# A change to a kernel

A Trainium2 kernel in raw Bass. Each change is traced through the code before it is run; then its result is given, and at the end why.

## The inputs

From the reference program:

~~~python
kernel_name = 'mk_flamingo_gated_d4_seqx_r8_b0d937'
~~~

The reference program's inputs, by name, type and shape:

~~~text
x: float32 [4, 256, 256]
ctx_1024: float32 [4, 256, 128]
g_xattn: float32 [4]
g_ffn: float32 [4]
L0_xattn_in_proj_w: float32 [256, 128]
L0_xattn_conv_w: float32 [256, 4]
L0_xattn_conv_b: float32 [256]
L0_xattn_x_proj_w: float32 [40, 256]
L0_xattn_dt_proj_w: float32 [256, 8]
L0_xattn_dt_proj_b: float32 [256]
L0_xattn_A_log: float32 [256, 16]
L0_xattn_D: float32 [256]
L0_ffn_w_gate: float32 [1024, 256]
L0_ffn_w_up: float32 [1024, 256]
L0_ffn_w_down: float32 [256, 1024]
L1_xattn_Wq: float32 [256, 2048]
L1_xattn_Wk: float32 [128, 2048]
L1_xattn_Wv: float32 [128, 2048]
L1_xattn_Wo: float32 [2048, 256]
L1_xattn_gq: float32 [128]
L1_xattn_gk: float32 [128]
L1_ffn_gate_w: float32 [16, 256]
L1_ffn_expert_gate_up: float32 [16, 352, 256]
L1_ffn_expert_down: float32 [16, 256, 176]
L1_ffn_shared_gate_up: float32 [1408, 256]
L1_ffn_shared_down: float32 [256, 704]
L1_ffn_shared_gate_vec: float32 [1, 256]
L2_xattn_Wq: float32 [128, 128]
L2_xattn_bq: float32 [128]
L2_xattn_Wk: float32 [128, 128]
L2_xattn_bk: float32 [128]
L2_ffn_W1: float32 [1024, 256]
L2_ffn_W2: float32 [256, 1024]
L2_ffn_W3: float32 [1024, 256]
L3_xattn_Wq: float32 [128, 128]
L3_xattn_bq: float32 [128]
L3_xattn_Wk: float32 [128, 128]
L3_xattn_bk: float32 [128]
L3_ffn_gate_weight: float32 [8, 256]
L3_ffn_gate_up_weights: float32 [8, 352, 256]
L3_ffn_down_weights: float32 [8, 256, 176]
L3_ffn_shared_gate_up: float32 [704, 256]
L3_ffn_shared_down: float32 [256, 352]
~~~

## The kernel

This version passes the check below. Parts that the changes do not touch are left out, as marked.

~~~python
def flamingo_kernel(nc, dram, out):
    import concourse.bass as bass
    from concourse import mybir
    from contextlib import ExitStack
    f32, bf16, f32r = mybir.dt.float32, mybir.dt.bfloat16, mybir.dt.float32r
    ALU, ACT = mybir.AluOpType, mybir.ActivationFunctionType
    AX = mybir.AxisListType.X
    P = 128
    DM, TOK, HALF = 256, 1024, 512
    NT, TH = TOK // P, HALF // P
    KC = DM // P
    NS = 16
    HEADS = 16
    HEADS2 = 2 * HEADS
    I0, I2 = 1024, 1024
    E1, F1, TOP1 = 16, 176, 4
    E3, F3, TOP3 = 8, 176, 2
    I1, I3 = 20 * F1, 10 * F3
    NJ = {1: -(-I1 // P), 2: I2 // P, 3: -(-I3 // P)}
    GU, WJ = 2 * KC * P, 2 * KC * P + DM
    J1A = 10
    J3S = 2 * F3 // P
# ... lines 23 to 25 left out
    at = {"fixed": -(-nc.sbuf_base // 64) * 64}
    limit = nc.sbuf_usable_end
    def place(region, name, shape, dt=f32):
        size = 2 if dt == bf16 else 4
        for n in shape[1:]:
            size *= n
        size = -(-size // 64) * 64
        t = nc.alloc_sbuf_tensor_at(name, shape, dt, offset=at[region])
        at[region] += size
        assert at[region] <= limit, (name, at[region], limit)
        return t
# ... lines 37 to 48 left out
    ident = place("fixed", "ident_f", [P, P])
    identb = place("fixed", "ident_b", [P, P], bf16)
# ... lines 51 to 75 left out
    f2w = place("A2", "f2_w", [P, NJ[2], WJ])
    attT = {l: place("A2", f"att_T{l}", [P, KC, 2, HALF]) for l in (2, 3)}
    at["WM"] = at["A2"] - 2 * KC * 4 * HALF
    wmix = place("WM", "w2_mix", [P, 2, DM])
    at["AW2"], at["AW3"] = at["A2"] - 2 * KC * 4 * HALF - 2 * P * 4, at["A2"] - 2 * P * 4
# ... lines 81 to 93 stand in the diff
    u1 = place("Bm", "m_u1", [P, 2, HALF])
    dlt1 = place("Bm", "m_delta1", [P, 2, HALF])
    at["Bf"] = at["Bm"]
# ... lines 97 to 154 left out
    assert at["B1a"] <= at["B1"]
    sg = [place("W2", f"f_silu{i}", [P, HALF]) for i in range(2)]
    hh, hl = ([place("W2", f"f_h_{n}{i}", [P, HALF], f32r) for i in range(2)] for n in ("hi", "lo"))
    wgh, wgl = ([place("W2", f"f_wgu_{n}{i}", [P, GU], f32r) for i in range(2)] for n in ("hi", "lo"))
# ... lines 159 to 169 stand in the diff
    aP = place("W2", "am_P", [P, DM])
    am = place("W2", "am_cols", [P, 8])
    aqk = [place("W2", f"am_{n}", [P, HALF]) for n in "qk"]
# ... lines 173 to 177 left out
    ps = stack.enter_context(nc.psum_tensor("psum", [P, 8, 512], f32))
    psb = ps[:, :, :].bitcast(bf16)
    sems = {}
    def S(name):
        if name not in sems:
            sems[name] = stack.enter_context(nc.semaphore(name))
        return sems[name]
    LOADS = [
        ("ctxT", ctxT, 0, "ctx"), ("m_in", m_in, 0, "ctx"), ("small", small, 0, "small"),
        ("x", x, 0, "x"), ("m_xw", m_xw, 0, "ssm"), ("m_dtw", m_dtw, 0, "ssm"),
        ("sel_bc", sel_bc, 0, "sel_bc"),
        ("ident", ident, 0, "ident"), ("w0raw", w0raw, 0, "w0"), ("wvT0", wvT, 0, "value"), ("wo0", wo, 0, "value"),
# ... lines 190 to 199 stand in the diff
    SPLIT_AT = NT - 4
    KEY_BANKS = (4, 2, 3, 7)
# ... lines 202 to 209 left out
    def loaded(eng, *names):
        for n in names:
            group, count = load_count[n]
            eng.wait_ge(S("ld_" + group), count)
    def chain(eng, sem):
        n = [0]
        def link(ins):
            n[0] += 1
            ins.then_inc(S(sem), 1)
            eng.wait_ge(S(sem), n[0])
# ... lines 220 to 228 left out
    G0 = {1: 0, 2: 2 * NJ[1], 3: 2 * (NJ[1] + NJ[2])}
    FT = [(l, h, 2 * (l - 1) + h, j) for l in (1, 2, 3) for h in range(2) for j in range(NJ[l])]
    FN = len(FT)
    FIRST = [G0[l] + h * NJ[l] for l in (1, 2, 3) for h in range(2)] + [FN]
    WEIGHTED = [l == 1 or (l == 3 and j >= J3S) for l, h, q, j in FT]
    ROUTED = [sum(WEIGHTED[:g]) for g in range(FN + 1)]
    beside = {}
    def put(place_, *what):
# ... lines 237 to 243 stand in the diff
                                    ("aT", l, h, 0), ("aT", l, h, 1), ("apply", l, h, 0), ("apply", l, h, 1))):
            put(p, *what)
    def put_map(p, l):
        for s_ in range(14):
            put(p, "map", l, s_)
            if 2 <= s_ % 7 < 6:
                put(p + 1, "map_norm", l, s_)
# ... lines 251 to 257 stand in the diff
        put(p, "mix", 2 * n)
    for n, p in enumerate((44, 48, 52, P1, P1 + 6, P1 + 10, P1 + 14, P1 + 19)):
        put(p, "butterfly", n)
    put_norm(2, 0, P1 + 30, P1 + 33, P1 + 35, P1 + 37)
    put_map(P1 + 12, 3)
    put_attention(2, 1, P2 + 2, P2 + 3, P2 + 5, P2 + 6, P2 + 7, P2 + 8, P2 + 9)
# ... lines 264 to 275 stand in the diff
            return f1a[:, j, :] if j < J1A else f1b[:, j - J1A, :]
        return (f2w if l == 2 else f3w)[:, j, :]
    block = stack.enter_context(nc.Block())
# ... lines 279 to 299 stand in the diff
        sp.wait_ge(S("stored"), 32)
    @block.tensor
    def _(pe):
        mm = nc.tensor.matmul
# ... lines 304 to 313 left out
        def ssm(k):
# ... lines 315 to 332 left out
            def broadcast_B(g):
                if g:
                    pe.wait_ge(S("m_Bcopy"), g)
                mm(ps[:, 2, :], sel_bc[:, g % NS, :], bcs[g // NS][:, :], start=True, stop=True).then_inc(S("m_B"), 1)
# ... lines 337 to 348 left out
            for g in range(2 * NS + 1):
# ... lines 350 to 353 left out
                if g < 2 * NS:
                    mm(ps[:, 3, :], sel_bc[:, NS + g % NS, :], bcs[g // NS][:, :], start=True, stop=True).then_inc(S("m_C"), 1)
# ... lines 356 to 361 left out
                if g in VALUE_AT:
# ... lines 363 to 370 left out
                    mm(ps[:, 4 + v % 2, 0:DM], wvT[:, v % (HEADS // 2), :], wo[:, v % (HEADS // 2), :], start=True, stop=True).then_inc(S("wvo_psum"), 1)
                if g == 5:
# ... lines 373 to 375 left out
                    mm(ps[:, 5, 256:259], ones[:, :], wabs[:, 0:3], start=True, stop=True).then_inc(S("wabs_sum"), 1)
# ... lines 377 to 464 left out
        def gate_up(g):
            l, h, q, j = FT[g]
            xh, xl = xTp[h]
            if g == 0:
                pe.wait_ge(S("b7_free"), KC)
            elif j == 0:
                pe.wait_ge(S("b7_free"), bank7.index(("xT", l, h, 1)) + 1)
# ... lines 472 to 474 left out
            if g >= 2:
                pe.wait_ge(S("f_sg"), g - 1)
                pe.wait_ge(S("f_m"), g - 1)
                pe.wait_ge(S("f_hl"), g - 1)
            for b in range(2):
                for c in range(KC):
                    sl = slice((b * KC + c) * P, (b * KC + c + 1) * P)
# ... lines 482 to 497 stand in the diff
            for t in (t0, t0 + 1):
                sl = slice(t * P, (t + 1) * P)
                for c in range(KC):
# ... lines 501 to 511 stand in the diff
            last_down, last_hidden_T = ffn0_rest
            pe.wait_ge(S("xT_ready"), 1)
            def keys_queries(i):
# ... lines 515 to 530 left out
                if i in (KB, KB + 1):
                    c = i - KB
                    pe.wait_ge(S("a_kT"), i)
                    pe.wait_ge(S("ln_done"), ln_index[("F1", 0)])
                    for t in range(TH):
                        last = nc.tensor.transpose(ps[:, 7, t * P:(t + 1) * P], xn[0][:, t, c * P:(c + 1) * P], ident[:, :])
                    last.then_inc(S("b7_put"), 1)
                if i == KB + 2:
                    pe.wait_ge(S("a_kT"), i)
                    pe.wait_ge(S("b7_free"), KC)
# ... lines 541 to 547 left out
            def keys_T(i):
                pe.wait_ge(S("a_ktok"), min(i + 1, KB))
                if i >= KB:
                    pe.wait_ge(S("b7_free"), i - KB + 1)
# ... lines 552 to 559 left out
            for i in range(HEADS2 + 2):
# ... lines 561 to 587 left out
                if i == HEADS2 - 2:
                    router_logits(1, 0, 2).then_inc(S("b7_put"), 1)
                if i + 1 < HEADS2:
                    query_sums(i + 1)
                if i == HEADS2:
                    pe.wait_ge(S("a_exp"), HEADS2)
# ... lines 594 to 600 stand in the diff
                        pe.wait_ge(S("a_al"), i - 1)
                    for t in range(TH):
                        b, qb = t // 2, t % 2
                        for kv in range(2):
                            last = nc.tensor.transpose(ps[:, 4 + b, kv * DM + qb * P:kv * DM + (qb + 1) * P],
                                                       Pm[(i - 1) % 2][:, t, kv * P:(kv + 1) * P], ident[:, :])
                    last.then_inc(S("a_pt"), 1)
                if i + 1 < HEADS2:
                    keys_T(i + 1)
# ... lines 610 to 616 stand in the diff
                    pe.wait_ge(S("a_vol"), i - 1)
                    if i == HEADS + 2:
# ... lines 619 to 625 left out
        def use_bank7(w):
            n = bank7.index(w)
            if n:
                pe.wait_ge(S("b7_free"), n)
        def side(place_):
            for w in beside.get(place_, ()):
                kind = w[0]
                if kind == "xT" or kind == "aT":
                    _, l, h, c = w
                    use_bank7(w)
                    pe.wait_ge(S("ln_done"), ln_index[("F" if kind == "xT" else "A") + str(l), h])
# ... lines 637 to 641 left out
                elif kind == "logits_half":
                    _, l, h = w
                    use_bank7(("logits", l, h))
                    router_logits(l, h, 0)
                    continue
                elif kind == "cmbT":
# ... lines 648 to 654 stand in the diff
                    use_bank7(w)
                    if s_ < 2:
                        loaded(pe, "am3k")
                        last = mm(ps[:, 7, :], aw[2 * (l - 2) + s_][:, :], ctxT[:, b * HALF:(b + 1) * HALF], start=True, stop=True)
# ... lines 659 to 681 left out
                last.then_inc(S("b7_put"), 1)
        def ffns(k):
            def down(g):
# ... lines 685 to 689 left out
                for t in range(TH):
                    sl = slice(t * P, (t + 1) * P)
                    last = mm3(ps[:, t // 2, (t % 2) * DM:(t % 2 + 1) * DM], hh[g % 2][:, sl], hl[g % 2][:, sl],
# ... lines 693 to 700 stand in the diff
                if g >= 2:
                    down(g - 2)
# ... lines 703 to 714 left out
    def _(act):
        A = nc.scalar.activation
        link = chain(act, "act_chain")
# ... lines 718 to 729 left out
        def ssm(k):
# ... lines 731 to 743 left out
            def gate(h):
# ... lines 745 to 844 left out
        def quantised_inputs(h):
                act.wait_ge(S("q_xTp"), h + 1)
                copy(xqT[h][:, :, :].rearrange("p c t -> p (c t)"), psb[:, 4, :]).then_inc(S("q_xT"), 1)
        def ffn0(k):
            GATE = (3, 2)
            def hidden_copied(t):
# ... lines 851 to 853 left out
                copy(hqT[:, :, :].rearrange("p j t -> p (j t)"), psb[:, 5, :]).then_inc(S("q_hT"), 1)
# ... lines 855 to 903 left out
        def d_hi(g):
            l, h, q, j = FT[g]
            if l == 2 and j == 0:
                act.wait_ge(S("w2_mixed"), 8)
# ... lines 908 to 920 stand in the diff
                A(rc[:, 3, :], rl[:, :, e], ACT.Exp, scale=-1.0)
            A(rp[:, :, 0:e], rw[:, :, 0:e], ACT.Exp).then_inc(S("f_ex"), 1)
        def attn1(k, last_hidden_copy):
# ... lines 924 to 927 left out
            def squares(i):
# ... lines 929 to 934 left out
                if i in (KB, KB + 1):
                    act.wait_ge(S("b7_put"), i - KB + 1)
# ... lines 937 to 958 left out
            for i in range(HEADS2 + 1):
# ... lines 960 to 983 left out
                    keys_hi(i + 1)
                if i == HEADS2 - 2:
# ... lines 986 to 991 stand in the diff
                        act.wait_ge(S("a_pt"), i - 1)
                    if i:
# ... lines 994 to 998 left out
                if i == HEADS + 3:
                    loaded(act, "f1r")
                    copy(wrh[:, :, :], fr[1][:, :, :]).then_inc(S("r_wh"), 1)
            ac_hi(HEADS2 - 1)
            copy(scratch[:, 0:8], tg[:, :]).then_inc(S("act_step"), 1)
        def bank7_put(w):
            act.wait_ge(S("b7_put"), bank7.index(w) + 1)
        def side(place_):
            for w in beside.get(place_, ()):
                kind = w[0]
# ... lines 1009 to 1012 left out
                elif kind == "aT":
                    bank7_put(w)
                    copy(xnT[:, w[3], :], ps[:, 7, :]).then_inc(S("b7_free"), 1)
# ... lines 1016 to 1018 left out
                elif kind == "router_w":
                    loaded(act, "f3r")
                    copy(wrh[:, :, :], fr[3][:, :, :]).then_inc(S("r_wh"), 1)
                elif kind == "map":
                    _, l, s_ = w
                    b, s_ = s_ // 7, s_ % 7
                    if s_ < 2:
                        bank7_put(w)
                        A(aqk[s_][:, :], ps[:, 7, :], ACT.Identity,
                          bias=small[:, c_b + 2 * (l - 2) + s_:c_b + 2 * (l - 2) + s_ + 1]).then_inc(S("b7_free"), 1)
# ... lines 1029 to 1031 left out
        def ffns(k):
            def rows_hi(g):
                if not WEIGHTED[g]:
                    act.wait_ge(S("f_m"), g + 1)
                else:
                    act.wait_ge(S("f_h"), ROUTED[g] + 1)
# ... lines 1038 to 1040 left out
            for g in range(FN + 1):
                if g:
                    rows_hi(g - 1)
# ... lines 1044 to 1049 stand in the diff
                    d_hi(g + 1)
                side(2 * g + 1)
        for k, s in enumerate(ORDER):
            if s == "A1":
                attn1(k, last_hidden_copy)
            elif s == "M":
# ... lines 1056 to 1061 left out
    def _(dve):
        V = nc.vector
        link = chain(dve, "dve_chain")
# ... lines 1065 to 1099 left out
        def quantise_weights():
            dve.wait_ge(S("wabs_sum"), 1)
            link(V.tensor_scalar(wscale[:, :], ps[:, 5, 256:259], 1.0 / (DM * I0), EPS, ALU.mult, ALU.add))
            V.reciprocal(winv[:, :], wscale[:, :]).then_inc(S("w_scales"), 1)
            dve.wait_ge(S("w_scales"), 1)
        def ssm(k):
# ... lines 1106 to 1111 left out
            V.tensor_scalar(gqk[:, :], small[:, c_gq:c_gq + 1], small[:, c_gk:c_gk + 1], SCALE, ALU.mult, ALU.mult).then_inc(S("gqk_ready"), 1)
# ... lines 1113 to 1123 left out
            def gate_scales(h):
                dve.wait_ge(S("ln_rstd"), n_tail[0])
                V.tensor_copy(zr[h][:, :], rstd[:, :])
                V.scalar_tensor_tensor(zb[h][:, :], mv[:, :, 0], -1.0, rstd[:, :], ALU.mult, ALU.mult).then_inc(S("ln_done"), 1)
# ... lines 1128 to 1139 left out
            def remainder(h):
                y, w, lnw = SOFTPLUS[h]
                dve.wait_ge(S("m_w"), h + 1)
                V.scalar_tensor_tensor(du[h][:, :, :], w[:, :, :], 1.0, y[:, :, :], ALU.subtract, ALU.subtract).then_inc(S("m_rem"), 1)
# ... lines 1144 to 1148 left out
            def delta(h):
# ... lines 1150 to 1154 left out
                V.tensor_tensor(du[h][:, :, :], dlt[h][:, :, :], u[h][:, :, :], ALU.mult).then_inc(S("m_du"), 1)
# ... lines 1156 to 1187 left out
            for g in range(2 * NS + 1):
                if g < 2 * NS:
# ... lines 1190 to 1192 left out
                    for e in range(2):
                        dve.wait_ge(S("m_dA"), 2 * g + e + 1)
                        V.tensor_tensor_scan(hst[g % 2][:, e, :], ps[:, 6 + e, :], dBu[g % 2][:, e, :], 0.0, ALU.mult, ALU.add).then_inc(S("m_h"), 1)
                if g:
# ... lines 1197 to 1200 left out
                    V.tensor_tensor(hC[(g - 1) % 2][:, :, :], hst[(g - 1) % 2][:, :, :], bc(ps[:, 3, :].unsqueeze(1), [P, 2, HALF]),
                                    ALU.mult).then_inc(S("m_hC"), 1)
# ... lines 1203 to 1219 left out
        def quantise_x(h):
# ... lines 1221 to 1226 left out
                V.tensor_scalar(q[:, 0:4], s_, wscale[:, 0:1], None, ALU.mult).then_inc(S("q_s"), 1)
                V.tensor_scalar(su, s_, wscale[:, 1:2], None, ALU.mult)
        def row_scales(h):
            dve.wait_ge(S("ln_rstd"), n_tail[0])
            V.tensor_copy(zr[h][:, :], rstd[:, :])
            V.scalar_tensor_tensor(zb[h][:, :], mv[:, :, 0], -1.0, rstd[:, :], ALU.mult, ALU.mult).then_inc(S("f0_scales"), 1)
        def quantised(h):
            dve.wait_ge(S("q_rx"), h + 1)
            V.tensor_scalar(xq[h][:, :, :], xqa[:, :, :], MAGIC, 127.0, ALU.subtract, ALU.min).then_inc(S("q_xq"), 1)
        def ffn0(k):
            UP = (6, 7)
            def output(t):
                dve.wait_ge(S("q_down"), t + 1)
                V.scalar_tensor_tensor(x[:, t, :], ps[:, t % 2, 0:DM], qs[t // TH][:, 20 + t % TH:21 + t % TH], x[:, t, :],
                                       ALU.mult, ALU.add).then_inc(S("q_out"), 1)
            def within_8_bits(t):
# ... lines 1243 to 1245 left out
                V.tensor_scalar(hq[:, :], h0a[t % 2][:, :], MAGIC, 127.0, ALU.subtract, ALU.min).then_inc(S("q_hq"), 1)
            for t in range(NT):
# ... lines 1248 to 1252 left out
                for n in range(2):
# ... lines 1254 to 1256 left out
                    V.scalar_tensor_tensor(h0[t % 2][:, sl], ps[:, UP[n], :], q[:, 16 + t % TH:17 + t % TH],
                                           sg0[t % 2][:, sl], ALU.mult, ALU.mult).then_inc(S("q_h"), 1)
# ... lines 1259 to 1261 left out
                V.reciprocal(r[:, 2:3], r[:, 1:2]).then_inc(S("q_inv"), 1)
# ... lines 1263 to 1287 left out
        def first_key_norms():
            dve.wait_ge(S("a_ksq"), 1)
            for b in range(2):
# ... lines 1291 to 1297 stand in the diff
            dve.wait_ge(S("b7_free"), bank7.index(("logits", l, h)) + 1)
            V.memset(rp[:, :, e:24], -1.0)
# ... lines 1300 to 1306 stand in the diff
            link(V.reciprocal(rc[:, 1, :], rc[:, 1, :]))
            link(V.tensor_tensor(rp[:, :, 0:e], rp[:, :, 0:e], bc(rc[:, 1, :].unsqueeze(2), [P, TH, e]), ALU.mult))
            for t in range(TH):
                last = V.max(rt[:, t, :], rp[:, t, 0:e])
# ... lines 1311 to 1317 stand in the diff
                last = V.match_replace(rr[:, t, :], rt[:, t, :], rp[:, t, :], 0.0)
            link(last)
            link(V.tensor_tensor(rw[:, :, 0:e], rp[:, :, 0:e], rr[:, :, 0:e], ALU.subtract))
            if l == 1:
                link(V.tensor_reduce(rc[:, 2, :], rw[:, :, 0:e], AX, ALU.add))
# ... lines 1323 to 1344 stand in the diff
                dve.wait_ge(S("a_ksq"), i + 1)
                dve.wait_ge(S("a_rk"), i)
                V.tensor_reduce(rks[:, :], ktok[(i + TH - 1) // TH % 2][:, (i + TH - 1) % TH, :, :], AX, ALU.add).then_inc(S("a_rks"), 1)
            def queries_lo(i):
                dve.wait_ge(S("a_qh"), i + 1)
                V.tensor_tensor(ql[i % 2][:, :], ps[:, 6, :], qh[i % 2][:, :].bitcast(f32), ALU.subtract).then_inc(S("a_ql"), 1)
            def keys_scaled(i):
# ... lines 1352 to 1357 left out
                else:
                    g, t = (i + TH - 1) // TH, (i + TH - 1) % TH
                    dve.wait_ge(S("a_rks"), i + 1)
                    V.tensor_tensor(ktok[g % 2][:, t, :, :], ps[:, 7, :].rearrange("p (n d) -> p n d", n=4),
                                    bc(rk[:, :].unsqueeze(2), [P, 4, P]), ALU.mult).then_inc(S("a_ktok"), 1)
# ... lines 1363 to 1367 left out
            def keys_lo(i):
                dve.wait_ge(S("a_kh"), i + 1)
                V.scalar_tensor_tensor(kl[:, :], ps[:, 7, :], gqk[:, :], kh[:, :].bitcast(f32), ALU.mult, ALU.subtract).then_inc(S("a_kT"), 1)
            def ac_lo(i):
                dve.wait_ge(S("a_ah"), i + 1)
                V.tensor_tensor(al[:, :], ps[:, AC_BANK[i], :], ah[:, :].bitcast(f32), ALU.subtract).then_inc(S("a_al"), 1)
            def probs_lo(i):
                dve.wait_ge(S("a_pts"), i + 1)
                V.tensor_tensor(PTl[:, :, :], ps[:, 4:6, :], PTh[:, :, :].bitcast(f32), ALU.subtract).then_inc(S("a_ptl"), 1)
# ... lines 1377 to 1383 left out
            for i in range(HEADS2):
# ... lines 1385 to 1394 left out
                if i + 1 in (KB, KB + 1):
                    c = i + 1 - KB
                    dve.wait_ge(S("f_xT_hi"), c + 1)
                    V.tensor_tensor(xTl[:, c, :], ps[:, 7, :], xTh[:, c, :].bitcast(f32), ALU.subtract).then_inc(S("b7_free"), 1)
# ... lines 1399 to 1405 left out
                V.scalar_tensor_tensor(nb[:, :], mx[:, :], -1.0, rq[i % 2][:, :], ALU.mult, ALU.mult).then_inc(S("a_nb"), 1)
                if i + 1 < HEADS2:
                    query_norms(i + 1)
                    if i == HEADS2 - 2:
                        dve.wait_ge(S("b7_put"), bank7.index(("logits", 1, 0)) + 1)
# ... lines 1411 to 1425 left out
                    variance()
                if i in (HEADS + 5, HEADS + 6):
# ... lines 1428 to 1435 stand in the diff
                V.reciprocal(ri[:, :], rs[:, :]).then_inc(S("a_ri"), 1)
# ... lines 1437 to 1443 stand in the diff
        def bank7_put(w):
            dve.wait_ge(S("b7_put"), bank7.index(w) + 1)
        def side(place_):
            for w in beside.get(place_, ()):
                kind = w[0]
                if kind == "residual":
# ... lines 1450 to 1457 left out
                elif kind == "xT":
                    _, l, h, c = w
                    n = bank7.index(w)
                    dve.wait_ge(S("f_xT_hi"), sum(1 for v in bank7[:n + 1] if v[0] == "xT"))
                    V.tensor_tensor(xTp[h][1][:, c, :], ps[:, 7, :], xTp[h][0][:, c, :].bitcast(f32),
                                    ALU.subtract).then_inc(S("b7_free"), 1)
                elif kind == "apply":
# ... lines 1465 to 1468 left out
                    V.scalar_tensor_tensor(xv, ps[:, 7, :], tg[:, c:c + 1], xv, ALU.mult, ALU.add).then_inc(S("b7_free"), 1)
                    dve.wait_ge(S("b7_free"), bank7.index(w) + 1)
                elif kind == "logits":
                    bank7_put(w)
                    take_logits(w[1], w[2])
                elif kind == "route":
# ... lines 1475 to 1485 stand in the diff
                    n = 8 * (l - 2) + 4 * b + s_ - 1
                    bank7_put(w)
                    if s_ < 6:
                        V.tensor_reduce(am[:, 0:1], ps[:, 7, 0:DM], AX, ALU.max).then_inc(S("am_max"), 1)
                    if s_ > 2:
                        t = s_ - 3
                        last = V.tensor_copy(attT[l][:, :, b, t * P:(t + 1) * P], ps[:, 7, DM:2 * DM].rearrange("p (c m) -> p c m", c=KC))
                        if s_ == 6:
                            last.then_inc(S("b7_free"), 1)
# ... lines 1495 to 1497 left out
                    V.tensor_scalar(am[:, 1:2], am[:, 0:1], -1.0, None, ALU.mult).then_inc(S("am_nb"), 1)
                elif kind == "map_norm":
# ... lines 1500 to 1503 left out
                    V.tensor_scalar(aP[:, :], aP[:, :], am[:, 3:4], None, ALU.mult).then_inc(S("am_pn"), 1)
                    dve.wait_ge(S("am_pn"), n)
                    V.tensor_copy(scratch[:, 13:14], epsc[:, :]).then_inc(S("b7_free"), 1)
                elif kind == "mix":
# ... lines 1508 to 1511 left out
                    V.tensor_tensor(f2w[:, j + 1, GU:WJ], wmix[:, 0, :], wmix[:, 1, :], ALU.subtract).then_inc(S("b7_free"), 1)
                    dve.wait_ge(S("b7_free"), bank7.index(w) + 1)
                elif kind == "butterfly":
# ... lines 1515 to 1517 left out
                    link(V.tensor_tensor(wmix[:, 0, :], lo_, hi_, ALU.subtract))
                    link(V.tensor_tensor(lo_, lo_, hi_, ALU.add))
                    V.tensor_copy(hi_, wmix[:, 0, :]).then_inc(S("w2_mixed"), 1)
# ... lines 1521 to 1529 stand in the diff
                    dve.wait_ge(S("f_down"), g - 1)
                V.tensor_tensor(hl[g % 2][:, :], ps[:, 2 + 2 * (g % 2), :], hh[g % 2][:, :].bitcast(f32), ALU.subtract).then_inc(S("f_hl"), 1)
            for g in range(FN + 1):
                if g:
                    if WEIGHTED[g - 1]:
# ... lines 1535 to 1547 left out
            dve.wait_ge(S("f_down"), FN)
# ... lines 1549 to 1560 left out
    def _(pool):
# ... lines 1562 to 1567 left out
        def parts(i):
            pool.wait_ge(S("a_wh"), i + 1)
            G.tensor_tensor(awl[i % 2][:, :].rearrange("p (c n) -> p c n", c=KC), wq[:, :, (i % HEADS) * P:(i % HEADS + 1) * P],
                            awh[i % 2][:, :].bitcast(f32).rearrange("p (c n) -> p c n", c=KC), ALU.subtract).then_inc(S("a_w"), 1)
        def context_lo(h):
            sl = slice(h * HALF, (h + 1) * HALF)
            pool.wait_ge(S("a_ch"), 1)
            G.tensor_tensor(cl[:, sl], ctxT[:, sl], ch[:, sl].bitcast(f32), ALU.subtract).then_inc(S("a_ctx"), 1)
        def key_weights_lo(n):
            sl = slice(n * HALF, (n + 1) * HALF)
            pool.wait_ge(S("a_wkh"), n + 1)
            G.tensor_tensor(wkl[:, sl], wk[:, sl], wkh[:, sl].bitcast(f32), ALU.subtract).then_inc(S("a_wk"), 1)
        def value_parts(i):
            pool.wait_ge(S("a_voh"), i + 1)
            G.tensor_tensor(vol[i % 2][:, :], wvo[:, i % HEADS, :], voh[i % 2][:, :].bitcast(f32), ALU.subtract).then_inc(S("a_vol"), 1)
        def norms(i):
# ... lines 1584 to 1587 left out
            G.tensor_scalar(r[:, :], s_[:, :], 1.0 / P, EPS, ALU.mult, ALU.add).then_inc(S("a_rk_var"), 1)
            pool.wait_ge(S("a_rk_var"), i + 1)
            G.tensor_tensor(r[:, :], r[:, :], mhalf[:, :] if i else bc(mhalf[:, 0:1], [P, 4 * TH]), ALU.pow).then_inc(S("a_rk"), 1)
        def norm_q(i):
# ... lines 1592 to 1594 left out
            G.tensor_scalar(rq[i % 2][:, :], rqs[:, :], 1.0 / P, EPS, ALU.mult, ALU.add).then_inc(S("a_rq_var"), 1)
            pool.wait_ge(S("a_rq_var"), i + 1)
            G.tensor_tensor(rq[i % 2][:, :], rq[i % 2][:, :], mhalf[:, :], ALU.pow).then_inc(S("a_rq"), 1)
        def gu_lo(g):
            l, h, q, j = FT[g]
            pool.wait_ge(S("f_wgh"), g + 1)
            G.tensor_tensor(wgl[g % 2][:, :], raw_w(l, j)[:, 0:GU], wgh[g % 2][:, :].bitcast(f32), ALU.subtract).then_inc(S("f_wg"), 1)
        def d_lo(g):
# ... lines 1603 to 1606 left out
            G.tensor_tensor(wdl[g % 3][:, :], raw_w(l, j)[:, GU:WJ], wdh[g % 3][:, :].bitcast(f32), ALU.subtract).then_inc(S("f_wd"), 1)
        def router_lo(l):
            pool.wait_ge(S("r_wh"), 1 if l == 1 else 2)
            G.tensor_tensor(wrl[:, :, :], fr[l][:, :, :], wrh[:, :, :].bitcast(f32), ALU.subtract).then_inc(S("r_w"), 1)
# ... lines 1611 to 1619 left out
        for k, s in enumerate(ORDER):
# ... lines 1621 to 1633 left out
            if s == "A1":
                pool.wait_ge(S("a_ctkh"), 1)
                G.tensor_tensor(ctkl[:, :, :], ctk[:, :, :], ctkh[:, :, :].bitcast(f32), ALU.subtract).then_inc(S("a_ctk"), 1)
                norm_q(0)
                rstd_of()
                for i in range(HEADS2 + 1):
# ... lines 1640 to 1652 left out
                    if i < HEADS2:
                        pool.wait_ge(S("a_ri"), i + 1)
                        G.tensor_tensor(Pm[i % 2][:, :, :], Pm[i % 2][:, :, :], bc(ri[:, :].unsqueeze(2), [P, TH, DM]), ALU.mult).then_inc(S("a_pn"), 1)
# ... lines 1656 to 1669 left out
            if s == "M":
                for g in range(2 * NS):
# ... lines 1672 to 1675 left out
                    G.tensor_tensor(dBu[g % 2][:, :, :], du[g // NS][:, :, :], bc(Bs[g % 3][:, :].unsqueeze(1), [P, 2, HALF]),
                                    ALU.mult).then_inc(S("m_dBu"), 1)
# ... lines 1678 to 1680 left out
def kernel(**inputs):
# ... lines 1682 to 1687 left out
    P = 128
# ... lines 1689 to 1700 left out
    small[:, 18:20] = f["L0_xattn_dt_proj_b"].reshape(2, P).T
    small[:, 20:52] = rows(f["L0_xattn_A_log"]).reshape(P, 32)
    small[:, 52:54] = f["L0_xattn_D"].reshape(2, P).T
    for c, name in enumerate(["L1_xattn_gq", "L1_xattn_gk", "L2_xattn_bq", "L2_xattn_bk", "L3_xattn_bq", "L3_xattn_bk"]):
        small[:, 54 + c] = f[name]
    def selector(owner, width, parts, rows_=96):
        s = np.zeros((rows_, width), np.float32)
# ... lines 1708 to 1722 stand in the diff
        had = np.block([[had, had], [had, -had]])
    xp = f["L0_xattn_x_proj_w"]
    bcw = np.concatenate([xp[8:40]] * 3 + [xp[0:8]]).T
    def tiles(gate, up, down):
        n = -(-gate.shape[0] // P)
        g, u_, d = (pad_rows(w) for w in (gate, up, down))
        gu = [w.reshape(n, P, 2, P).transpose(3, 0, 2, 1).reshape(P, n, 256) for w in (g, u_)]
        return np.concatenate(gu + [d.reshape(n, P, 256).transpose(1, 0, 2)], 2)
    def experts_and_shared(gu, shared_gu, down, shared_down, shared_first):
        w, ws = gu.shape[1] // 2, shared_gu.shape[0] // 2
        order = -1 if shared_first else 1
        gate, up = (np.concatenate([gu[:, p * w:(p + 1) * w].reshape(-1, 256), shared_gu[p * ws:(p + 1) * ws]][::order]) for p in (0, 1))
        return tiles(gate, up, np.concatenate([down.transpose(0, 2, 1).reshape(-1, 256), shared_down.T][::order]))
    def router(w):
        return rows(np.concatenate([w, np.zeros((32 - w.shape[0], 256), w.dtype)]).T)
    wvT = f["L1_xattn_Wv"].reshape(128, 16, 128).transpose(2, 1, 0)
    wo = rows(f["L1_xattn_Wo"])
    f1w = experts_and_shared(f["L1_ffn_expert_gate_up"], f["L1_ffn_shared_gate_up"], f["L1_ffn_expert_down"], f["L1_ffn_shared_down"], False)
    arrays = {
        "x": rows(x), "ctk": rows(ctx), "ctxT": ctx.T, "small": small,
# ... lines 1743 to 1749 stand in the diff
        "m_dtw": np.concatenate([np.zeros((96, 256), np.float32), f["L0_xattn_dt_proj_w"].T]),
        "wq": rows(f["L1_xattn_Wq"]), "wk": f["L1_xattn_Wk"],
        "wvT0": wvT[:, :8], "wvT1": wvT[:, 8:], "wo0": wo[:, :8], "wo1": wo[:, 8:],
        "f1a": f1w[:, :10], "f1b": f1w[:, 10:],
        "f1r": router(np.concatenate([f["L1_ffn_gate_w"], f["L1_ffn_shared_gate_vec"]])),
# ... lines 1755 to 1770 left out
~~~

## The check

Each version is built for the chip and then run in the instruction-level simulator with its race detector on. The run must end, and the outputs must be finite and agree with the reference within bounds. A version can fail by a data race, a semaphore race, a deadlock, NaN or inf, wrong values, a read of memory that it has not written, or a refusal by the build. The simulator fills memory that was never written with NaN and refuses most reads of bytes that still belong to an earlier tile.

## Change 1, to the kernel above

~~~diff
--- before.py
+++ after.py
@@ -81,13 +81,14 @@
     aw = [place(f"AW{l}", f"am_w{n}{l}", [P, P]) for l in (2, 3) for n in "qk"]
     at["B"] = max(at["A1"], at["A2"])
     at["B0"] = at["B1"] = at["B3"] = at["B"]
-    sel = {1: place("B1", "sel1", [96, NJ[1], P], bf16)}
+    cw = {1: [place("B1", f"f1_cw{i}", [P, HALF]) for i in range(3)]}
+    at["B1"] += 1024
     fr = {1: place("B1", "f1_router", [P, KC, 32])}
     f1a = place("B1", "f1_wa", [P, J1A, WJ])
     at["B1a"] = at["B1"]
     f1b = place("B1", "f1_wb", [P, NJ[1] - J1A, WJ])
     f3w = place("B3", "f3_w", [P, NJ[3], WJ])
-    sel[3] = place("B3", "sel3", [96, NJ[3], P], bf16)
+    cw[3] = [place("B3", f"f3_cw{i}", [P, HALF]) for i in range(3)]
     fr[3] = place("B3", "f3_router", [P, KC, 32])
     w0raw = place("B0", "w0_raw", [P, 3, KC * I0])
     at["Bm"] = at["B0"]
@@ -159,11 +160,12 @@
     wdh, wdl = ([place("W2", f"f_wd_{n}{i}", [P, DM], f32r) for i in range(3)] for n in ("hi", "lo"))
     def router_buffers(region, tag):
         return tuple(place(region, f"r_{n}{tag}", shape, dt) for n, shape, dt in
-                     (("combine", [P, TH, 96], bf16), ("logits", [P, TH, 24], f32), ("probs", [P, TH, 24], f32),
+                     (("logits", [P, TH, 24], f32), ("probs", [P, TH, 24], f32),
                       ("replaced", [P, TH, 24], f32), ("top", [P, TH, 8], f32), ("weights", [P, TH, 24], f32), ("columns", [P, 4, TH], f32)))
     routing = router_buffers("W2", "")
     at["W2"] = max(at["W2"], at["qsq"])
-    cmbT = [place("W2", f"r_combine_T{i}", [96, HALF], bf16) for i in range(2)]
+    cmbT = place("W2", "r_weights_T", [24, HALF])
+    routed_rows = {(l, h): nc.dram_tensor(f"r_rows{l}{h}", (24, HALF), f32, kind="Internal").ap() for l in (1, 3) for h in range(2)}
     xTl1 = place("W2", "x_norm_T1_lo", [P, KC, HALF], f32r)
     first_routing = router_buffers("B1r", "_first")
     assert at["B1r"] <= at["Bf"]
@@ -190,10 +192,10 @@
         ("identb", identb, 0, "const"), ("ctk", ctk, 0, "const"), ("had", had, 0, "const"),
         ("wk", wk, 0, "qk"), ("wq", wq, 0, "qk"),
         ("wvT1", wvT, 0.5, "value"), ("wo1", wo, 0.5, "value"),
-        ("sel1", sel[1], 2, "route"), ("f1r", fr[1], 2, "route"), ("f1a", f1a, 2, "f1a"),
+        ("f1r", fr[1], 2, "route"), ("f1a", f1a, 2, "f1a"),
         ("f1b", f1b, 3, "f1b"), ("am2q", aw[0], 3, "map"), ("am2k", aw[1], 3, "map"), ("f2w", f2w, 3, "f2"),
         ("am3q", aw[2], 3, "map"), ("am3k", aw[3], 3, "map"),
-        ("sel3", sel[3], 4, "route"), ("f3r", fr[3], 4, "route"), ("f3w", f3w, 4, "f3"),
+        ("f3r", fr[3], 4, "route"), ("f3w", f3w, 4, "f3"),
     ]
     load_count = {name: (group, 16 * sum(1 for _, _, s2, g2 in LOADS if g2 == group and s2 <= step))
                   for name, _, step, group in LOADS}
@@ -237,7 +239,7 @@
         beside.setdefault(place_, []).append(what)
     def put_norm(l, h, *places):
         for p, what in zip(places, (("stats", (f"F{l}", h)), ("normalise", (f"F{l}", h)), ("xT", l, h, 0), ("xT", l, h, 1),
-                                    ("logits_half", l, h), ("logits", l, h), ("route", l, h), ("route_top", l, h), ("route_split", l, h), ("cmbT", l, h))):
+                                    ("logits_half", l, h), ("logits", l, h), ("route", l, h), ("route_top", l, h), ("cmbT", l, h))):
             put(p, *what)
     def put_attention(l, h, *places):
         for p, what in zip(places, (("residual", l - 1, h), ("stats", (f"A{l}", h)), ("normalise", (f"A{l}", h)),
@@ -251,7 +253,7 @@
                 p += 2
             p += 2
     P1, P2, P3, P4, P5 = (2 * FIRST[n] for n in range(1, 6))
-    put_norm(1, 1, 3, 5, 6, 7, 8, 9, 10, 13, 15, 18)
+    put_norm(1, 1, 3, 5, 6, 7, 8, 9, 10, 13, 15)
     put_map(12, 2)
     put_attention(2, 0, P1 + 2, P1 + 4, P1 + 8, P1 + 13, P1 + 15, P1 + 18, P1 + 22)
     for n, p in enumerate((22, 26, 30, 40)):
@@ -264,12 +266,24 @@
     put_norm(2, 1, P2 + 9, P2 + 10, P2 + 12, P2 + 13)
     put(P3 + 2, "router_w", 3)
     put_attention(3, 0, P3 + 2, P3 + 3, P3 + 5, P3 + 6, P3 + 7, P3 + 8, P3 + 9)
-    put_norm(3, 0, P3 + 9, P3 + 10, P3 + 12, P3 + 13, P3 + 14, P3 + 15, P4, P4 + 1, P4 + 3, P4 + 4)
+    put_norm(3, 0, P3 + 9, P3 + 10, P3 + 12, P3 + 13, P3 + 14, P3 + 15, P4, P4 + 1, P4 + 2)
     put_attention(3, 1, P4 + 2, P4 + 5, P4 + 7, P4 + 9, P4 + 11, P4 + 13, P4 + 15)
-    put_norm(3, 1, P4 + 17, P4 + 19, P4 + 20, P4 + 22, P4 + 23, P4 + 24, P4 + 26, P5, P5 + 2, P5 + 4)
+    put_norm(3, 1, P4 + 17, P4 + 19, P4 + 20, P4 + 22, P4 + 23, P4 + 24, P4 + 26, P5, P5 + 1)
     put(P5 + 3, "residual", 3, 0)
+    cmb_at = {w[1:]: p // 2 for p in beside for w in beside[p] if w[0] == "cmbT"}
     bank7 = [("xT", 1, 0, 0), ("xT", 1, 0, 1), ("logits", 1, 0), ("cmbT", 1, 0)]
     bank7 += [w for p in sorted(beside) for w in beside[p] if w[0] in ("xT", "logits", "cmbT", "map", "mix", "aT", "apply")]
+    def owner(l, column):
+        if l == 1:
+            return min(column // F1, E1)
+        return E3 if column < 2 * F3 else min(column // F3 - 2, E3 - 1)
+    def pieces(l, j):
+        cuts = [p for p in range(P) if p == 0 or owner(l, j * P + p) != owner(l, j * P + p - 1)] + [P]
+        return [(a, b, owner(l, j * P + a)) for a, b in zip(cuts, cuts[1:])]
+    CW_LOADED = [16 * sum(len(pieces(FT[f][0], FT[f][3])) for f in range(g + 1) if WEIGHTED[f] and ROUTED[f] % 3 == ROUTED[g] % 3)
+                 for g in range(FN)]
+    CW_AT = [max(g - 2, cmb_at[FT[g][0], FT[g][1]] + 1 if FT[g][:2] != (1, 0) else -1) if WEIGHTED[g] else None for g in range(FN)]
+    routed_index = {(1, 0): 0, (1, 1): 1, (3, 0): 2, (3, 1): 3}
     VALUE_AT = [2 * v for v in range(HEADS // 2)] + [NS + 6 + v for v in range(HEADS // 2)]
     def raw_w(l, j):
         if l == 1:
@@ -279,21 +293,30 @@
     @block.sync
     def _(sp):
         reached = 0
+        def store_rows(l, h):
+            n = (E1 if l == 1 else E3) + 1
+            sp.wait_ge(S("b7_free"), bank7.index(("cmbT", l, h)) + 1)
+            sp.dma_start(routed_rows[l, h][0:n, :], cmbT[0:n, :]).then_inc(S("cw_stored"), 16)
         for name, dst, step, group in LOADS:
             if step > reached:
                 if step == 4:
                     sp.wait_ge(S("f_wg"), G0[2])
                     sp.wait_ge(S("f_wd"), G0[2])
-                    sp.wait_ge(S("f_cw"), G0[2])
+                    store_rows(1, 1)
+                    sp.wait_ge(S("f_h"), G0[2])
                 elif step == 0.5:
                     sp.wait_ge(S("wvo_copied"), HEADS // 2)
                 elif step == 2:
                     sp.wait_ge(S("q_out"), NT)
                 else:
+                    if step == 3:
+                        store_rows(1, 0)
                     begin(sp, step)
                 reached = step
             full = tuple(slice(None) for _ in dst.shape)
             sp.dma_start(dst[full], dram[name]).then_inc(S("ld_" + group), 16)
+        store_rows(3, 0)
+        store_rows(3, 1)
         for h in range(2):
             sp.wait_ge(S("x_final"), h + 1)
             sp.dma_start(out[:, h * TH:(h + 1) * TH, :], x[:, h * TH:(h + 1) * TH, :]).then_inc(S("stored"), 16)
@@ -482,16 +505,6 @@
                     last = mm3(ps[:, 2 + 2 * (g % 2) + b, :], wgh[g % 2][:, sl], wgl[g % 2][:, sl], xh[:, c, :], xl[:, c, :],
                                c == 0, c == KC - 1)
                 last.then_inc(S("f_up" if b else "f_gate"), 1)
-        def combine(g):
-            l, h, q, j = FT[g]
-            if not WEIGHTED[g]:
-                return
-            if j == (0 if l == 1 else J3S):
-                pe.wait_ge(S("b7_free"), bank7.index(("cmbT", l, h)) + 1)
-                loaded(pe, f"sel{l}")
-            if ROUTED[g]:
-                pe.wait_ge(S("f_h"), ROUTED[g])
-            mm(ps[:, 6 if g else 7, :], sel[l][:, j, :], cmbT[h][:, :], start=True, stop=True).then_inc(S("f_cw"), 1)
         def router_logits(l, h, t0):
             xh, xl = xTp[h]
             pe.wait_ge(S("r_w"), 1 if l == 1 else 2)
@@ -501,11 +514,11 @@
                     last = mm3(ps[:, 7, t * 32:(t + 1) * 32], xh[:, c, sl], xl[:, c, sl], wrh[:, c, :], wrl[:, c, :],
                                c == 0, c == KC - 1)
             return last
-        def cmb_of(l, h):
-            return (first_routing if (l, h) == (1, 0) else routing)[0]
-        def combine_T(cmb):
+        def weights_T(l, h):
+            rw = (first_routing if (l, h) == (1, 0) else routing)[4]
+            n = (E1 if l == 1 else E3) + 1
             for t in range(TH):
-                last = nc.tensor.transpose(psb[0:96, 7, t * P:(t + 1) * P], cmb[:, t, :], identb[:, :])
+                last = nc.tensor.transpose(ps[0:n, 7, t * P:(t + 1) * P], rw[:, t, 0:n], ident[:, :])
             return last
         def attn1(k, ffn0_rest):
             loaded(pe, "wq", "wk", "ctk")
@@ -594,7 +607,7 @@
                     gate_up(0)
                     pe.wait_ge(S("a_kT"), HEADS2)
                     pe.wait_ge(S("f_cmb"), 1)
-                    combine_T(cmb_of(1, 0)).then_inc(S("b7_put"), 1)
+                    weights_T(1, 0).then_inc(S("b7_put"), 1)
                 if 1 <= i <= HEADS2:
                     pe.wait_ge(S("a_pn"), i)
                     if i > 1:
@@ -610,7 +623,6 @@
                 if i == 2:
                     pe.wait_ge(S("xT_ready"), 2)
                 if i == HEADS2 + 1:
-                    combine(0)
                     gate_up(1)
                 if i >= 2:
                     pe.wait_ge(S("a_al"), i - 1)
@@ -648,7 +660,7 @@
                     _, l, h = w
                     use_bank7(w)
                     pe.wait_ge(S("f_cmb"), (0 if l == 1 else 2) + h + 1)
-                    last = combine_T(cmb_of(l, h))
+                    last = weights_T(l, h)
                 elif kind == "map":
                     _, l, s_ = w
                     b, s_ = s_ // 7, s_ % 7
@@ -693,8 +705,6 @@
                                wdh[g % 3][:, :], wdl[g % 3][:, :], j == 0 and t % 2 == 0, j == NJ[l] - 1, skip_group_check=True)
                 last.then_inc(S("f_down"), 1)
             for g in range(FN + 2):
-                if 2 <= g <= FN:
-                    combine(g - 1)
                 if 2 <= g < FN:
                     gate_up(g)
                 side(2 * g)
@@ -908,13 +918,21 @@
             if g >= 3:
                 act.wait_ge(S("f_down"), g - 2)
             copy(wdh[g % 3][:, :], raw_w(l, j)[:, GU:WJ]).then_inc(S("f_wdh"), 1)
+        def routing_rows(g):
+            l, h, q, j = FT[g]
+            r = ROUTED[g]
+            act.wait_ge(S("cw_stored"), 16 * (routed_index[l, h] + 1))
+            if r >= 3:
+                act.wait_ge(S("f_h"), r - 2)
+            for a, b, row in pieces(l, j):
+                nc.scalar.dma_start(cw[l][r % 3][a:b, :], routed_rows[l, h][row, :].partition_broadcast(b - a)).then_inc(S(f"cw_loaded{r % 3}"), 16)
         def silu(g):
             act.wait_ge(S("f_gate"), g + 1)
             if g >= 2:
-                act.wait_ge(S("f_h" if WEIGHTED[g - 2] else "f_m"), ROUTED[g - 2] + 1 if WEIGHTED[g - 2] else g - 1)
+                act.wait_ge(S("f_m"), g - 1)
             A(sg[g % 2][:, :], ps[:, 2 + 2 * (g % 2), :], ACT.Silu).then_inc(S("f_sg"), 1)
         def router_exp(l, h):
-            rl, rp, rw, rc = ((first_routing if (l, h) == (1, 0) else routing)[n] for n in (1, 2, 5, 6))
+            rl, rp, rw, rc = ((first_routing if (l, h) == (1, 0) else routing)[n] for n in (0, 1, 4, 5))
             e = E1 if l == 1 else E3
             act.wait_ge(S("f_shift"), (0 if l == 1 else 2) + h + 1)
             if l == 1:
@@ -986,6 +1004,8 @@
                     router_exp(1, 0)
                 if i == HEADS2:
                     d_hi(0)
+                    for g in range(3):
+                        routing_rows(g)
                 if i < HEADS2:
                     act.wait_ge(S("a_nb"), i + 1)
                     if i > 1:
@@ -1044,6 +1064,9 @@
                 if 0 < g < FN:
                     silu(g)
                 side(2 * g)
+                for f in range(max(g, 3), min(g + 3, FN)):
+                    if CW_AT[f] == g:
+                        routing_rows(f)
                 if g + 2 < FN:
                     gu_hi(g + 2)
                 if g + 1 < FN:
@@ -1291,7 +1314,7 @@
                 last = V.tensor_reduce(rks0[:, 8 * b:8 * b + 8], Pm[b][:, :, :].rearrange("p t (c d) -> p (t c) d", c=2), AX, ALU.add)
             last.then_inc(S("a_rks"), 1)
         def take_logits(l, h):
-            cmb, rl, rp, rr, rt, rw, rc = first_routing if (l, h) == (1, 0) else routing
+            rl, rp, rr, rt, rw, rc = first_routing if (l, h) == (1, 0) else routing
             e = E1 if l == 1 else E3
             nl = e + 1 if l == 1 else e
             V.tensor_copy(rl[:, :, 0:nl], ps[:, 7, 0:TH * 32].rearrange("p (t n) -> p t n", t=TH)[:, :, 0:nl]).then_inc(S("b7_free"), 1)
@@ -1300,7 +1323,7 @@
             link(V.tensor_reduce(rc[:, 0, :], rl[:, :, 0:e], AX, ALU.max))
             V.tensor_tensor(rw[:, :, 0:e], rl[:, :, 0:e], bc(rc[:, 0, :].unsqueeze(2), [P, TH, e]), ALU.subtract).then_inc(S("f_shift"), 1)
         def router(l, h):
-            cmb, rl, rp, rr, rt, rw, rc = first_routing if (l, h) == (1, 0) else routing
+            rl, rp, rr, rt, rw, rc = first_routing if (l, h) == (1, 0) else routing
             e, top = (E1, TOP1) if l == 1 else (E3, TOP3)
             dve.wait_ge(S("f_ex"), (0 if l == 1 else 2) + h + 1)
             link(V.tensor_reduce(rc[:, 1, :], rp[:, :, 0:e], AX, ALU.add))
@@ -1311,7 +1334,7 @@
             link(last)
             link(V.memset(rt[:, :, top:8], -1.0))
         def router_top(l, h):
-            cmb, rl, rp, rr, rt, rw, rc = first_routing if (l, h) == (1, 0) else routing
+            rl, rp, rr, rt, rw, rc = first_routing if (l, h) == (1, 0) else routing
             e = E1 if l == 1 else E3
             n = e + 1
             for t in range(TH):
@@ -1323,22 +1346,13 @@
                 link(V.reciprocal(rc[:, 2, :], rc[:, 2, :]))
                 link(V.tensor_tensor(rw[:, :, 0:e], rw[:, :, 0:e], bc(rc[:, 2, :].unsqueeze(2), [P, TH, e]), ALU.mult))
                 link(V.tensor_scalar(rc[:, 3, :], rc[:, 3, :], 1.0, None, ALU.add))
-                link(V.reciprocal(rw[:, :, e], rc[:, 3, :]))
+                V.reciprocal(rw[:, :, e], rc[:, 3, :]).then_inc(S("f_cmb"), 1)
             else:
-                link(V.memset(rw[:, :, e:n], 1.0))
-        def router_split(l, h):
-            cmb, rl, rp, rr, rt, rw, rc = first_routing if (l, h) == (1, 0) else routing
-            n = (E1 if l == 1 else E3) + 1
-            link(V.memset(cmb[:, :, :], 0.0))
-            link(V.tensor_copy(cmb[:, :, 0:n], rw[:, :, 0:n]))
-            link(V.tensor_tensor(rr[:, :, 0:n], rw[:, :, 0:n], cmb[:, :, 0:n], ALU.subtract))
-            link(V.tensor_copy(cmb[:, :, 32:32 + n], rr[:, :, 0:n]))
-            V.tensor_tensor(cmb[:, :, 64:64 + n], rr[:, :, 0:n], cmb[:, :, 32:32 + n], ALU.subtract).then_inc(S("f_cmb"), 1)
+                V.memset(rw[:, :, e:n], 1.0).then_inc(S("f_cmb"), 1)
         def silu_up(g):
             dve.wait_ge(S("f_up"), g + 1)
             dve.wait_ge(S("f_sg"), g + 1)
-            last = sg[g % 2][:, :] if WEIGHTED[g] else ps[:, 2 + 2 * (g % 2), :]
-            V.tensor_tensor(last, sg[g % 2][:, :], ps[:, 3 + 2 * (g % 2), :], ALU.mult).then_inc(S("f_m"), 1)
+            V.tensor_tensor(ps[:, 2 + 2 * (g % 2), :], sg[g % 2][:, :], ps[:, 3 + 2 * (g % 2), :], ALU.mult).then_inc(S("f_m"), 1)
         def attn1(k, last_output):
             x_lo(1, (6, 5), xTh, xTl)
             def key_norms(i):
@@ -1428,8 +1442,6 @@
                     normalise_rows(0, xn[0], 2 * (i - HEADS - 5), 2)
                 if i == HEADS2 - 2:
                     router(1, 0)
-                if i == HEADS2 - 1:
-                    router_split(1, 0)
                 dve.wait_ge(S("a_exp"), i + 1)
                 if i:
                     dve.wait_ge(S("a_pn"), i)
@@ -1437,7 +1449,7 @@
             ac_lo(HEADS2 - 2)
             dve.wait_ge(S("a_ac"), HEADS2 - 1)
             dve.wait_ge(S("b7_put"), bank7.index(("cmbT", 1, 0)) + 1)
-            V.tensor_copy(cmbT[0][:, :], psb[0:96, 7, 0:HALF]).then_inc(S("b7_free"), 1)
+            V.tensor_copy(cmbT[0:E1 + 1, :], ps[0:E1 + 1, 7, :]).then_inc(S("b7_free"), 1)
             silu_up(0)
             probs_lo(HEADS2 - 1)
             ac_lo(HEADS2 - 1)
@@ -1475,11 +1487,11 @@
                     router(w[1], w[2])
                 elif kind == "route_top":
                     router_top(w[1], w[2])
-                elif kind == "route_split":
-                    router_split(w[1], w[2])
                 elif kind == "cmbT":
                     bank7_put(w)
-                    V.tensor_copy(cmbT[w[2]][:, :], psb[0:96, 7, 0:HALF]).then_inc(S("b7_free"), 1)
+                    n = (E1 if w[1] == 1 else E3) + 1
+                    dve.wait_ge(S("cw_stored"), 16 * routed_index[w[1:]])
+                    V.tensor_copy(cmbT[0:n, :], ps[0:n, 7, :]).then_inc(S("b7_free"), 1)
                 elif kind == "map" and w[2] % 7 >= 2:
                     _, l, s_ = w
                     b, s_ = s_ // 7, s_ % 7
@@ -1521,9 +1533,10 @@
                     dve.wait_ge(S("w2_mixed"), n + 1)
         def ffns(k):
             def weighted(g):
+                gate = ps[:, 2 + 2 * (g % 2), :]
                 dve.wait_ge(S("f_m"), g + 1)
-                dve.wait_ge(S("f_cw"), ROUTED[g] + 1)
-                V.tensor_tensor(ps[:, 2 + 2 * (g % 2), :], sg[g % 2][:, :], ps[:, 6 if g else 7, :], ALU.mult).then_inc(S("f_h"), 1)
+                dve.wait_ge(S(f"cw_loaded{ROUTED[g] % 3}"), CW_LOADED[g])
+                V.tensor_tensor(gate, gate, cw[FT[g][0]][ROUTED[g] % 3][:, :], ALU.mult).then_inc(S("f_h"), 1)
             def rows_lo(g):
                 dve.wait_ge(S("f_hh"), g + 1)
                 if g >= 2:
@@ -1708,15 +1721,6 @@
         for p in parts:
             s[p + owner, np.arange(width)] = 1.0
         return s.astype(ml_dtypes.bfloat16)
-    def experts(e, fdim, shared_width, shared_first):
-        n = e * fdim + shared_width
-        owner = np.minimum(np.arange(n) // fdim, e)
-        if shared_first:
-            owner = np.roll(owner, shared_width)
-        full = -(-n // P) * P
-        s = np.zeros((96, full), ml_dtypes.bfloat16)
-        s[:, :n] = selector(owner, n, (0, 32, 64))
-        return s.reshape(96, -1, P)
     bc_owner = np.repeat(np.arange(32), P)
     had = np.array([[1.0]], np.float32)
     while had.shape[0] < P:
@@ -1743,7 +1747,6 @@
         "ident": np.eye(P, dtype=np.float32), "identb": np.eye(P, dtype=np.float32).astype(ml_dtypes.bfloat16),
         "had": had * np.float32(1024.0 ** -0.5),
         "sel_bc": selector(bc_owner, 32 * P, (0, 32, 64)).reshape(96, 32, P),
-        "sel1": experts(16, 176, 704, False), "sel3": experts(8, 176, 352, True),
         "w0raw": np.stack([rows(f["L0_ffn_w_gate"].T).reshape(P, -1), rows(f["L0_ffn_w_up"].T).reshape(P, -1),
                            rows(f["L0_ffn_w_down"].T).reshape(P, -1)], 1),
         "m_in": f["L0_xattn_in_proj_w"].T, "m_xw": rows(bcw),
~~~

### Trace

1. Hunks in order.
   - `sel[1]` becomes three f32 `cw[1]` buffers plus 1024 bytes. `sel[3]` becomes three `cw[3]` buffers.
   - The router buffers lose `combine`. `cmbT` becomes one f32 [24, 512] buffer, and four Internal DRAM tensors `routed_rows` appear.
   - The `sel` loads go.
   - `put_norm` loses `route_split`, and the place lists shrink.
   - `cmb_at`, `owner`, `pieces`, `CW_LOADED`, `CW_AT` and `routed_index` are new.
   - SP gains `store_rows` (semaphore `cw_stored`), and its step-4 wait changes from `f_cw` to `f_h`.
   - PE loses `combine`, and `combine_T` becomes `weights_T` (f32, bank 7).
   - ACT gains `routing_rows` (DMAs, semaphores `cw_loaded0..2`), and the second wait of `silu` is on `f_m` only.
   - DVE: tuples are re-indexed, `f_cmb` moves into `router_top`, `silu_up` always writes PSUM, and `cmbT` is copied in f32. `weighted` multiplies in place by `cw`.
   - The host drops `experts`, `sel1` and `sel3`.

2. Space. The old `sel1` takes 28·128·2 = 7168 bytes. The new form takes 3·2048 + 1024 = 7168, so `fr[1]`, `f1a` and `f1b` stay where they were. The old `sel3` takes 14·128·2 = 3584 and the new buffers 6144, so B3 grows by 2560. B3 holds 14·3072 = 43008 of weights plus 6144 and 256, which is 49408. B1 holds 7168 + 256 + 28·3072 = 93440 from the same base, so B3 stays below it. The `cmbT` pair took 2·1024 and the single one takes 2048. Space holds.

3. Do the owners match the removed host selector? Layer 1: `min(column // 176, 16)` gives the shared owner from column 2816, as `experts(16, 176, 704, False)` did. Layer 3: columns below 352 give row 8, and the rest give `column // 176 - 2`. Tile j=2 covers 256..383 and splits at 352 into row 8 and row 0. Padding columns from 1760 on get row 7, a finite weight on a padded tile. Row 8 of layer 3 is the memset 1.0. The mapping is right.

4. Are the tuple indices right? The new order is logits 0, probs 1, replaced 2, top 3, weights 4, columns 5. `router_exp` takes `(0, 1, 4, 5)` and `weights_T` takes `[4]`. Columns 0..e of `rw` are written before `f_cmb`, and the `link` calls order the earlier writes. The transpose is f32 in and f32 out with `ident`, 17 or 9 output partitions, four times 128 columns in bank 7. DVE copies PSUM to SBUF in f32. These operands are legal.

5. Can ACT hang at the end of `attn1`? At i=32 it runs `d_hi(0)` and then `routing_rows(0)`, which waits for `cw_stored` ≥ 16. SP gives that after `b7_free` ≥ 4, which comes from the DVE copy. Before the copy DVE runs `ac_lo(30)`, which needs `a_ah` ≥ 31 from ACT. The place of `ac_hi(30)` is among the omitted lines. The printed `if i:` after the `a_pt` wait is nested inside `if i < HEADS2`, which suggests that `ac_hi(30)` stands earlier in the iteration. The printed lines do not settle this place, so no fault is charged to it.

6. Is `cmbT` safe with a single buffer? DVE waits for `cw_stored` ≥ 16·`routed_index` before overwriting: 16, 32, 48 for (1,1), (3,0), (3,1). Each store follows a copy that waited for the preceding store, so only one store is in flight on that semaphore. The full multiple of 16 therefore means landed data, as the Trainium skill's DMA page requires.

7. Is `cw` reuse ordered? `routing_rows(g)` with r ≥ 3 waits for `f_h` ≥ r − 2, which is the multiplication that read slot r % 3 last. The next DMAs on `cw_loaded{r%3}` follow that wait, and the previous set was already awaited by `weighted`. One semaphore per slot keeps the counts clean. For g=0, j=0 covers columns 0..127: one piece, and `CW_LOADED[0]` = 16. For g=1, columns 128..255 split at 176: two pieces, 32 on semaphore 1. These agree.

8. When is the second store issued, and who needs it? The only call for (1,1) is in the step-4 branch of SP:
   `sp.wait_ge(S("f_wg"), G0[2])`, `sp.wait_ge(S("f_wd"), G0[2])`, `store_rows(1, 1)`.
   `NJ[1]` = ceil(3520/128) = 28, so `G0[2]` = 56. SP issues this store only once `f_wg` and `f_wd` have reached 56.

9. The consumer. `FT` puts (1, h=1) at g = 28..55. `put_norm(1, 1, 3, 5, 6, 7, 8, 9, 10, 13, 15)` puts its `cmbT` at place 15, so `cmb_at[1, 1]` = 7. `CW_AT[28]` = max(26, 8) = 26. In ACT trip g=26 the inner loop runs f = 26, 27, 28. For f=28 it calls `routing_rows(28)`, whose first wait is `act.wait_ge(S("cw_stored"), 16 * (routed_index[l, h] + 1))`, that is, 32. Only `store_rows(1, 0)` has run, so the value is 16.

10. Can `f_wg` reach 56 while ACT stands there? `f_wg` is incremented in Pool's `gu_lo(g)`, which first waits for `f_wgh` ≥ g + 1. Reaching 56 means `gu_lo(55)`, which needs ACT's weight copy for tile 55. In `ffns` that is `gu_hi(g + 2)` at g = 53, and it stands after the `CW_AT` loop. In trip 26 even `gu_hi(28)` is still behind the blocked wait. Likewise `f_wd` needs `f_wdh` through tile 55, from `d_hi(g + 1)` at g = 54. A wait blocks ACT's in-order stream, so neither copy is issued.

11. Does another route break the cycle? The first halves' tiles g = 0..27 need only `cw_stored` ≥ 16, so they proceed, and the DVE copy for (1,1) is unobstructed at place 15. SP, however, is in the step-4 branch before `store_rows(1, 1)`, and `LOADS` offers no earlier place. `store_rows(3, 0)` and `store_rows(3, 1)` come still later. The cycle is ACT on `cw_stored` 32, SP on `f_wg` 56, Pool on `f_wgh`, ACT.

12. The remaining places. `silu(g)` waits for `f_m` ≥ g − 1 before writing `sg[g % 2]`, whose only reader is now `silu_up(g-2)`, so that holds. The gate bank is protected in `gate_up` by omitted lines and later by the row splits. The added `sp.wait_ge(S("f_h"), G0[2])` uses 56, which equals the layer-1 weighted count and would be met if progress continued.

13. Weighing: the arithmetic, layout and slot handshakes agree with what they replace. The store of the second half's routing rows is queued behind counters that only the end of layer 1 can produce, while the middle of layer 1 needs those rows. This cycle forms on every schedule. The possible block of step 5 would also be a hang. The forecast is that execution stops with ACT, SP and Pool waiting on one another.

Verdict before the run: it deadlocks (chance of passing: 3 in 100).

### Result

The version deadlocked.

~~~text
DeadlockException: Deadlock detected!
simulate(): machine quiescent with 17 timeline(s) still parked — deadlock:
  core 0 I-11573: parked on SemWait { wait: SyncWait { sync_type: semaphore, id: 240, ant_name: Some("f_hh"), wait_mode: sem_ge_imm, wait_value: Some(27), wait_reg: None }, receive_overhead_ns: 11 }
  core 0 I-13326: parked on SemWait { wait: SyncWait { sync_type: semaphore, id: 235, ant_name: Some("f_wgh"), wait_mode: sem_ge_imm, wait_value: Some(29), wait_reg: None }, receive_overhead_ns: 35 }
  core 0 I-269: parked on SemWait { wait: SyncWait { sync_type: semaphore, id: 123, ant_name: Some("f_wg"), wait_mode: sem_ge_imm, wait_value: Some(56), wait_reg: None }, receive_overhead_ns: 0 }
[cut]
~~~

## Trying a fix

Steps 8 to 11 found it. I-269 is SP at `f_wg` 56, and I-13326 is Pool at `f_wgh` 29, `gu_lo(28)`. The `f_hh` 27 line is DVE's `rows_lo(26)`. The cut message omits ACT's wait. The store must precede SP's end-of-layer waits.

~~~diff
--- before.py
+++ after.py
@@ -301,7 +301,7 @@
             if step > reached:
                 if step == 4:
+                    store_rows(1, 1)
                     sp.wait_ge(S("f_wg"), G0[2])
                     sp.wait_ge(S("f_wd"), G0[2])
-                    store_rows(1, 1)
                     sp.wait_ge(S("f_h"), G0[2])
                 elif step == 0.5:
~~~

All step-3 loads are already issued when SP waits for the DVE copy of place 15, so `cw_stored` reaches 32 before ACT's trip 26 has to wait forever. The layer-3 stores still precede their consumers: trips 73 and 86 copy, trips 74 and 87 load. No count or space total changes. The remaining risk is a later race or layer-3 fault that the deadlock hid, since that part has never run. Chance of passing: 85 in 100.

The patched version passed the check.

The run confirms that `store_rows(1, 1)` behind SP's two counter waits was the fault. The one hunk ran alone, and the layer-3 stores passed too; it was not run on a chip. The patch cures the cycle and gives up no part of the change. "The store must precede SP's end-of-layer waits" holds for SP's queue only: a queue without those waits, with its own wait for the `cmbT` copy, could issue the store.

## Why change 1 failed

The deciding rule comes from the code: a wait holds back everything later in its engine's stream, so a store must not stand behind a count that needs work which its own consumer issues only after its wait for that store.

Before the change PE's `combine` read `cmbT[h]` directly after a `b7_free` wait, with one buffer per half, so no tile waited for SP to store that half's routing rows. A chip would hang too (not run): the semaphore waits cannot be satisfied, which the hangs page of the Trainium skill lists as a cause.

The trace in hindsight. The forecast was right. Steps 8 to 11 decided it.

Step 11 is false in "tiles g = 0..27 need only `cw_stored` ≥ 16, so they proceed". ACT stops in trip 26 after `rows_hi(25)` and `silu(26)`. Tile 26 lacks `rows_hi(26)` and tile 27 lacks `silu(27)`, as the parked wait for `f_hh` ≥ 27 shows. The cycle is unaffected.

Step 5 rested on left-out lines. The run passed that place, since it parked in trip 26, so the doubt is settled as no hang. Step 12 is false, from tile 2 on, where it says that omitted lines protect the gate bank in `gate_up`: there the printed `pe.wait_ge(S("f_hl"), g - 1)` does so, because `rows_lo(g - 2)` is the last reader of that bank. The conclusion of step 12 stands.

To carry over. When a change makes one engine fetch data that another queue must first store, compute the first trip that waits for the store. Check that no earlier wait in the storing queue needs, directly or through other engines, work which the waiting engine issues after that wait, be it in the same trip or a later one.
